# A change to a kernel

A Trainium2 kernel in Tile for eight cores. Each change is traced through the code before it is run; then its result is given, and at the end why.

## The inputs

From the reference program:

~~~python
kernel_name = 'mk_xattn_ffn_d1_seqx_r4_f7fc60'
~~~

The reference program's inputs, by name, type and shape, before any split over the cores:

~~~text
x: bfloat16 [4, 1024, 256]
ctx_768: bfloat16 [4, 154, 192]
L0_xattn_Wq: bfloat16 [256, 1024]
L0_xattn_Wk: bfloat16 [192, 1024]
L0_xattn_Wv: bfloat16 [192, 1024]
L0_xattn_Wo: bfloat16 [1024, 256]
L0_xattn_bo: bfloat16 [256]
L0_ffn_w_gate: bfloat16 [704, 256]
L0_ffn_w_up: bfloat16 [704, 256]
L0_ffn_w_down: bfloat16 [256, 704]
~~~

## The kernel

This version passes the check below.

~~~python
from concourse import mybir
import concourse.bass as bass
from concourse.masks import make_identity
from concourse.replica_groups import get_cc_xor_peer_info
F32 = mybir.dt.float32
BF = mybir.dt.bfloat16
U16 = mybir.dt.uint16
I32 = mybir.dt.int32
U32 = mybir.dt.uint32
ALU = mybir.AluOpType
ACT = mybir.ActivationFunctionType
AX = mybir.AxisListType
GROUP = [list(range(8))]
NA, NB, NC, W0, PM = 3, 3, 1, 6, "A"
QA, QB = 11.1 ** 0.5, 1.5 * 2.0 ** 25
OUT = (('s', 1), ('s', 0), ('w', 1), ('w', 0))
LATE = (2, 3)
ORDER = """
    st0 ctxT.p ve0 ctxT.a warm1 K1.p pw0 ap0 K2.p K2.d K1.a xT0.p xT0.d K1.d warm2 q02.p st1 K2.a ctxR q02.a q01.p
    q01.a q00.p w.0 K0.p ve1 q00.a w.1 K0.a VR0.p K3.p d01.p VR0.d w.2 e010.a e011.a w.3 q03.p V1.p pw1 K0.d K3.d
    d02.p V1.a ap1 w.4 warm1 V0.p e020.a q03.d e021.a w.5 d00.p w.6 r00.p V0.a e000.a K3.a xT1.p r01.p xT1.d q11.p
    e001.a r00.a q10.p q11.a av011.p VR1.p d03.p r01.a av011.a q12.p q10.d VR1.d e030.a w.7 q12.d av000.p e031.a
    r10.p av000.a q13.p w.8 w.9 av030.p d12.p r10.a q13.a av020.p e120.a av010.p av030.d av010.a w.10 av001.p
    av020.d d11.p ws.p av031.p e121.a e111.a e110.a r11.p av001.a av021.p d10.p nm0.r nm0 ws.d av031.a pt0.p
    av021.d r11.a pt0.d av110.p nm1.r av111.p av121.p e100.a e101.a nm1 d13.p av111.d pm0.p av110.d pt1.p e131.a
    av120.p av100.p wg.s e130.a av121.a bs0 av120.a pt1.d x10.d av101.p ba0 av130.p pm1.p av130.a av100.d av101.d
    nm2.r av131.p nm2 bs1 pt2.p av131.a ba1 x11.a ve20 pw20 nm3.r nm3 xn0.d gd.0 xn1.d pt2.a xc0.0 warm4 pt3.p
    pm2.p xc0.1 xc0.2 xc0.3 bs2 pt3.a xc0.4 gd.p gd.d xc0.5 ba2 xc0.6 xc0.7 pm3.p bs3 xc0.s xc0.8 ba3 ve21 x12.a
    wg.w warm4 xqT0.p pw21 xqT0.d warm1 g110.p g100.p x13.a g111.p xn3.d g110.a xn2.d g100.a g111.a g101.p g101.a
    IF warm2 g000.p g010.p g000.a xc1.0 xc1.1 xc1.2 hm1.d xc1.3g hc1.0 xc1.4 xc1.s g010.a xc1.5 g001.p hc1.1 xc1.6
    g001.a g011.p hc1.2 xc1.7 hc1.3 g011.a hm0.g xc1.8 hc1.4a hc0.0 warm9 xqT1.p xqT1.a warm2 g210.p hc1.5t hc1.6g
    hc0.1 g311.p g300.p g210.a g310.p g311.a g300.a g301.p hc0.2 hc1.s g310.a g301.a hc0.3 hc0.4 g201.p g201.a
    g211.p hc0.5 g211.a g200.p hc1.7 hc0.6 hc0.s hc0.7g g200.a hc0.8g hc1.8 hm3.d hm2.d ht1.p ht1.a hc3.0 hc2.0
    hc3.1 hc2.1 warm3 dn1.p hc3.2 ht0.p hc3.3g hc2.2 hc2.3 dn1.a os1 hc2.4 ht0.a hc3.s hc3.4a hc2.s warm3 dn0.p
    hc2.5 hc2.6 hc2.7 hc2.8 warm3 ht2.p hc3.5t dn0.a os0 hc3.6 ht2.d warm2 dn2.p dn2.a ow1 ow0 hc3.7 hc3.8 ht3.p
    ht3.d warm2 dn3.p dn3.d
"""
def input_shard_spec():
    eight = ("core_a", "core_b", "hbm")
    return {
        "x": (("core_a", "core_b"), "hbm", None),
        "ctx_768": (("core_a", "core_b"), None, None),
        "L0_ffn_w_gate": (eight, None),
        "L0_ffn_w_up": (eight, None),
        "L0_ffn_w_down": (eight, None),
    }
def kernel(tc, ins, outs):
    nc = tc.nc
    out = outs[0]
    x, ctx = ins["x"], ins["ctx_768"]
    Wq, Wk, Wv = ins["L0_xattn_Wq"], ins["L0_xattn_Wk"], ins["L0_xattn_Wv"]
    Wo, bo = ins["L0_xattn_Wo"], ins["L0_xattn_bo"]
    wg, wu, wd = ins["L0_ffn_w_gate"], ins["L0_ffn_w_up"], ins["L0_ffn_w_down"]
    T, MR = 4, 26
    E = mybir.EngineType
    EPS = 1e-5
    def bcast(ap, n):
        return ap.unsqueeze(len(ap.shape)).broadcast_to(list(ap.shape) + [n])
    with tc.sbuf_pool(name="const", bufs=1) as cp, tc.sbuf_pool(name="work", bufs=2) as wp, \
            tc.tile_pool(name="pd", bufs=NA, space=bass.MemoryType.PSUM) as pd, \
            tc.tile_pool(name="pq", bufs=NB, space=bass.MemoryType.PSUM) as pqa, \
            tc.tile_pool(name="pf", bufs=NC, space=bass.MemoryType.PSUM) as pf, \
            tc.tile_pool(name="pj", bufs=1, space=bass.MemoryType.PSUM) as pjp, \
            nc.allow_low_precision("bf16 working precision"):
        x_sb = cp.tile([128, T, 256], BF, name="x_sb")
        xv = x[0].rearrange("(t p) c -> p t c", p=128)
        ctx_a = cp.tile([128, 192], BF, name="ctx_a")
        ctx_b = cp.tile([MR, 192], BF, name="ctx_b")
        wk_sb = cp.tile([96, 2, 1024], BF, name="wk_sb")
        wq_sb = cp.tile([128, 2, 1024], BF, name="wq_sb")
        wv_sb = cp.tile([96, 2, 1024], BF, name="wv_sb")
        wo_sb = cp.tile([128, 8, 256], BF, name="wo_sb")
        wt = cp.tile([128, 704], BF, name="wt")
        bo_sb = cp.tile([1, 256], BF, name="bo_sb")
        junk = cp.tile([128, 512], BF, name="junk")
        nc.vector.memset(junk[:], 0.0)
        nc.vector.memset(wt[64:128, :], 0.0)
        nc.vector.memset(wt[0:64, 512:704], 0.0)
        nc.sync.dma_start(out=x_sb[:, 0:2], in_=xv[:, 0:2])
        nc.scalar.dma_start(out=ctx_a[:], in_=ctx[0, 0:128, :])
        nc.sync.dma_start(out=ctx_b[:], in_=ctx[0, 128:154, :])
        nc.scalar.dma_start(out=wk_sb[:], in_=Wk.rearrange("(k p) d -> p k d", p=96))
        nc.sync.dma_start(out=x_sb[:, 2:4], in_=xv[:, 2:4])
        nc.sync.dma_start(out=wq_sb[:], in_=Wq.rearrange("(k p) d -> p k d", p=128))
        nc.sync.dma_start(out=wt[0:88, 0:256], in_=wg[:, :])
        nc.sync.dma_start(out=wt[0:88, 256:512], in_=wu[:, :])
        nc.sync.dma_start(out=wt[96:128, :], in_=wd[:, :])
        nc.sync.dma_start(out=wv_sb[:], in_=Wv.rearrange("(k p) d -> p k d", p=96))
        wo_v = Wo.rearrange("(h c e) n -> e h c n", h=16, c=8)
        for e in range(8):
            nc.sync.dma_start(out=wo_sb[16 * e:16 * (e + 1)], in_=wo_v[e])
        nc.sync.dma_start(out=bo_sb[:], in_=bo[:].unsqueeze(0))
        ident = cp.tile([128, 128], BF, name="ident")
        make_identity(nc, ident[:])
        mhalf = cp.tile([128, 1], F32, name="mhalf")
        kR = cp.tile([128, 8, 64], BF, name="kR")
        ctxR = cp.tile([96, 2, 4, 32], BF, name="ctxR")
        vM = cp.tile([128, 16, 65], BF, name="vM")
        vR = cp.tile([128, 4, 4, 65], BF, name="vR")
        w_mine = cp.tile([128, 544], BF, name="w_mine")
        ones = cp.tile([128, 128], BF, name="ones")
        nc.vector.memset(mhalf[:], -0.5)
        nc.vector.memset(kR[:], 0.0)
        nc.vector.memset(ctxR[:], 0.0)
        nc.gpsimd.memset(w_mine[64:128, 512:544], 0.0)
        nc.gpsimd.memset(vR[:], 0.0)
        nc.gpsimd.memset(vM[:, :, 64:65], 1.0)
        for j in range(4):
            nc.gpsimd.memset(vR[32 * j:32 * j + MR, :, j, 64:65], 1.0)
        nc.gpsimd.memset(ones[:], 1.0)
        pj = pjp.tile([128, 512], F32, name="pj")
        ps = {}
        A = {}
        rings = {"A": (pd, "dd"), "B": (pqa, "qa"), "C": (pf, "ff")}
        def alloc(key, ring, shape, dt):
            pool, tag = rings[ring]
            ps[key] = pool.tile(shape, dt, name=tag)
            return ps[key]
        def atom(name):
            def reg(fn):
                A[name] = fn
                return fn
            return reg
        def warm(n):
            for _ in range(n):
                nc.tensor.matmul(pj[:], lhsT=junk[:, 0:128], rhs=junk[:], start=True, stop=True)
        def sb(name, shape, dt):
            return cp.tile(shape, dt, name=name)
        xnT = sb("xnT", [128, 2, 512], BF)
        xn1 = sb("xn1", [128, T, 256], BF)
        mv1 = sb("mv1", [128, T, 2], F32)
        st1 = sb("st1", [128, T, 6], F32)
        ve1 = sb("ve1", [128, T], F32)
        rs1 = sb("rs1", [128, T], F32)
        ctxT = sb("ctxT", [96, 2, 154], BF)
        kT = sb("kT", [128, 8, 128], BF)
        attn = sb("attn", [128, T, 1024], BF)
        qTa = sb("qT", [128, 8, 512], BF)
        etMa = sb("etM", [128, 16, 512], BF)
        etRa = sb("etR", [128, 4, 512], BF)
        qTs = [qTa[:, :, 256 * i:256 * (i + 1)] for i in range(2)]
        etMs = [etMa[:, :, 256 * i:256 * (i + 1)] for i in range(2)]
        etRs = [etRa[:, :, 256 * i:256 * (i + 1)] for i in range(2)]
        rall = sb("rall", [128, T, 16], BF)
        attnU = sb("attnU", [128, T, 65, 16], BF)
        aTs = sb("aT", [128, T, 8, 128], BF)
        x1s = sb("x1s", [128, T, 256], BF)
        o_mine = sb("o_mine", [128, T, 256], BF)
        xn2s = sb("xn2s", [128, T, 256], BF)
        xqs = sb("xqs", [128, T, 256], BF)
        xqTs = sb("xqTs", [128, T, 2, 128], BF)
        gua = sb("gu", [128, T, 2, 704], BF)
        gu = [[gua[:, t, w, :] for w in range(2)] for t in range(T)]
        hsa = sb("hh", [128, T, 704], BF)
        hs = [hsa[:, t, :] for t in range(T)]
        hqs = [sb(f"hq{t}", [128, 704], BF) for t in range(T)]
        hTs = [sb(f"hT{t}", [128, 6, 128], BF) for t in range(T)]
        st2 = sb("st2", [128, T, 6], F32)
        mv2 = sb("mv2", [128, T, 2], F32)
        ve2 = sb("ve2", [128, T], F32)
        rs2 = sb("rs2", [128, T], F32)
        nb2 = sb("nb2", [128, T], F32)
        w_all = sb("w_all", [128, 8, 544], BF)
        w_q = sb("w_q", [128, 704], BF)
        wb = wt[:].rearrange("p (b j) -> p b j", j=16)
        w_amax = sb("w_amax", [128, 44], F32)
        w_s = sb("w_s", [128, 44], F32)
        w_r = sb("w_r", [128, 44], F32)
        w_n = sb("w_n", [128, 704], F32)
        w_m = sb("w_m", [128, 704], F32)
        ok = [sb(f"ok{i}", [128, 64], F32) for i in range(2)]
        ok2 = sb("ok2", [128, 64], BF)
        cnt = sb("cnt", [1, 1], I32)
        warm(W0)
        @atom("ctxT.p")
        def _():
            tp = alloc("ctxT", "C", [128, 2, 256], BF)
            for k in range(2):
                nc.tensor.transpose(tp[0:96, k, 0:128], ctx_a[:, k * 96:(k + 1) * 96], ident[:])
                nc.tensor.transpose(tp[0:96, k, 128:154], ctx_b[:, k * 96:(k + 1) * 96], ident[0:MR, 0:MR])
        @atom("ctxT.a")
        def _():
            nc.scalar.copy(ctxT[:], ps["ctxT"][0:96, :, 0:154])
        @atom("ctxR")
        def _():
            for k in range(2):
                nc.vector.tensor_copy(ctxR[:, k, :, 0:MR], ctxT[:, k, 128:154].unsqueeze(1).broadcast_to([96, 4, MR]))
        def copy(eng, dst, src):
            (nc.scalar.copy if eng == "a" else nc.vector.tensor_copy)(dst, src)
        def def_half(hh):
            T2 = (2 * hh, 2 * hh + 1)
            hs2 = slice(2 * hh, 2 * hh + 2)
            @atom(f"st{hh}")
            def _():
                for t in T2:
                    nc.vector.bn_stats(st1[:, t, :], x_sb[:, t, :])
                for t in T2:
                    nc.vector.bn_aggr(mv1[:, t, :], st1[:, t, :])
            @atom(f"ve{hh}")
            def _():
                nc.vector.tensor_scalar(ve1[:, hs2], mv1[:, hs2, 1], EPS, None, op0=ALU.add)
            @atom(f"pw{hh}")
            def _():
                nc.gpsimd.tensor_tensor(rs1[:, hs2], ve1[:, hs2], mhalf[:].broadcast_to([128, 2]), op=ALU.pow)
            @atom(f"ap{hh}")
            def _():
                for t in T2:
                    nc.vector.tensor_scalar(xn1[:, t, :], x_sb[:, t, :], mv1[:, t, 0:1], rs1[:, t:t + 1],
                                            op0=ALU.subtract, op1=ALU.mult)
            @atom(f"xT{hh}.p")
            def _():
                tp = alloc(f"xT{hh}", "C", [128, 2, 2, 128], BF)
                for u, t in enumerate(T2):
                    for k in range(2):
                        nc.tensor.transpose(tp[:, k, u, :], xn1[:, t, k * 128:(k + 1) * 128], ident[:])
            @atom(f"xT{hh}.d")
            def _():
                nc.vector.tensor_copy(xnT[:, :, hh * 256:(hh + 1) * 256], ps[f"xT{hh}"][:].rearrange("p k u n -> p k (u n)"))
            def def_g(g):
                @atom(f"q{hh}{g}.p")
                def _():
                    pq = alloc(f"q{hh}{g}", "B", [128, 2, 256], F32)
                    for i in range(2):
                        c = g * 2 + i
                        for k in range(2):
                            nc.tensor.matmul(pq[:, i, :], lhsT=wq_sb[:, k, c * 128:(c + 1) * 128],
                                             rhs=xnT[:, k, hh * 256:(hh + 1) * 256], start=(k == 0), stop=(k == 1))
                for e in "ad":
                    @atom(f"q{hh}{g}.{e}")
                    def _(e=e):
                        copy(e, qTs[hh][:, g * 2:g * 2 + 2, :], ps[f"q{hh}{g}"][:])
                c = 2 * g
                @atom(f"d{hh}{g}.p")
                def _():
                    pdd = [alloc(f"d{hh}{g}{i}", "A", [128, 2, 256], F32) for i in range(2)]
                    for u in range(2):
                        for i in range(2):
                            nc.tensor.matmul(pdd[i][:, u, :], lhsT=kT[64 * i:64 * (i + 1), c + u, :],
                                             rhs=qTs[hh][64 * i:64 * (i + 1), c + u, :], start=True, stop=True)
                for i in range(2):
                    @atom(f"e{hh}{g}{i}.a")
                    def _(i=i):
                        nc.scalar.activation(etMs[hh][:, 2 * c + i:2 * c + i + 3:2, :], ps[f"d{hh}{g}{i}"][:], ACT.Exp, scale=0.125)
                for u in range(2):
                    @atom(f"av{hh}{g}{u}.p")
                    def _(u=u):
                        ts = slice(u * 128, (u + 1) * 128)
                        pa = alloc(f"av{hh}{g}{u}", "B", [128, 260], F32)
                        nc.tensor.matmul(pa[:], lhsT=etRs[hh][:, g, ts], rhs=vR[:, g].rearrange("p j d -> p (j d)"),
                                         start=True, stop=False, skip_group_check=True)
                        for j in range(4):
                            h = 4 * g + j
                            nc.tensor.matmul(pa[:, j * 65:(j + 1) * 65], lhsT=etMs[hh][:, h, ts], rhs=vM[:, h, :], start=False,
                                             stop=(j == 3), skip_group_check=True)
                    for e in "ad":
                        @atom(f"av{hh}{g}{u}.{e}")
                        def _(u=u, e=e):
                            copy(e, attnU[:, 2 * hh + u, :, 4 * g:4 * g + 4].rearrange("p d j -> p j d"),
                                 ps[f"av{hh}{g}{u}"][:].rearrange("p (j d) -> p j d", j=4))
            for g in range(4):
                def_g(g)
            for g2 in range(2):
                @atom(f"r{hh}{g2}.p")
                def _(g2=g2):
                    pr = alloc(f"r{hh}{g2}", "A", [128, 2, 256], F32)
                    for gi in range(2):
                        for i in range(2):
                            c = g2 * 4 + gi * 2 + i
                            nc.tensor.matmul(pr[64 * i:64 * (i + 1), gi, :], lhsT=kR[:, c, :], rhs=qTs[hh][:, c, :],
                                             start=True, stop=True)
                @atom(f"r{hh}{g2}.a")
                def _(g2=g2):
                    nc.scalar.activation(etRs[hh][:, g2 * 2:g2 * 2 + 2, :], ps[f"r{hh}{g2}"][:], ACT.Exp, scale=0.125)
            p = hh
            @atom(f"ve2{p}")
            def _():
                nc.vector.tensor_scalar(ve2[:, hs2], mv2[:, hs2, 1], EPS, None, op0=ALU.add)
            @atom(f"pw2{p}")
            def _():
                nc.gpsimd.tensor_tensor(rs2[:, hs2], ve2[:, hs2], mhalf[:].broadcast_to([128, 2]), op=ALU.pow)
            @atom(f"nb2{p}")
            def _():
                for t in T2:
                    nc.gpsimd.tensor_scalar(nb2[:, t:t + 1], mv2[:, t, 0:1], rs2[:, t:t + 1], -1.0, op0=ALU.mult, op1=ALU.mult)
            def_quant(f"xc{p}", xqs[:, hs2, :], xn2s[:, hs2, :], 2, 16)
            @atom(f"xqT{p}.p")
            def _():
                tpx = alloc(f"xqT{p}", "C", [128, 2, 2, 128], BF)
                for u, t in enumerate(T2):
                    for k in range(2):
                        nc.tensor.transpose(tpx[:, u, k, :], xqs[:, t, k * 128:(k + 1) * 128], ident[:])
            for e in "ad":
                @atom(f"xqT{p}.{e}")
                def _(e=e):
                    copy(e, xqTs[:, hs2], ps[f"xqT{p}"][:])
        def def_k(g):
            c0 = 2 * g
            @atom(f"K{g}.p")
            def _():
                pk = alloc(f"K{g}", "B", [128, 2, 256], F32)
                for c in (c0, c0 + 1):
                    for k in range(2):
                        nc.tensor.matmul(pk[:, c - c0, 0:154], lhsT=wk_sb[:, k, c * 128:(c + 1) * 128], rhs=ctxT[:, k, :],
                                         start=(k == 0), stop=(k == 1))
            @atom(f"K{g}.a")
            def _():
                nc.scalar.copy(kT[:, c0:c0 + 2, :], ps[f"K{g}"][:, :, 0:128])
            @atom(f"K{g}.d")
            def _():
                pk = ps[f"K{g}"]
                nc.vector.tensor_copy(kR[0:64, c0:c0 + 2, 0:MR], pk[0:64, :, 128:154])
                nc.vector.tensor_copy(kR[64:128, c0:c0 + 2, 32:32 + MR], pk[64:128, :, 128:154])
        for g in range(4):
            def_k(g)
        def def_v(hf):
            @atom(f"V{hf}.p")
            def _():
                pv = alloc(f"V{hf}", "C", [128, 512], F32)
                for k in range(2):
                    nc.tensor.matmul(pv[:], lhsT=ctxT[:, k, 0:128], rhs=wv_sb[:, k, hf * 512:(hf + 1) * 512],
                                     start=(k == 0), stop=(k == 1))
            for e in "ad":
                @atom(f"V{hf}.{e}")
                def _(e=e):
                    copy(e, vM[:, hf * 8:(hf + 1) * 8, 0:64], ps[f"V{hf}"][:].rearrange("p (h d) -> p h d", d=64))
            @atom(f"VR{hf}.p")
            def _():
                pv2 = alloc(f"VR{hf}", "C", [128, 512], F32)
                for k in range(2):
                    nc.tensor.matmul(pv2[:], lhsT=ctxR[:, k].rearrange("p j m -> p (j m)"),
                                     rhs=wv_sb[:, k, hf * 512:(hf + 1) * 512], start=(k == 0), stop=(k == 1))
            for e in "ad":
                @atom(f"VR{hf}.{e}")
                def _(e=e):
                    pv4 = ps[f"VR{hf}"][:].rearrange("p (g j d) -> p g j d", g=2, j=4)
                    for j in range(4):
                        copy(e, vR[32 * j:32 * (j + 1), hf * 2:hf * 2 + 2, j, 0:64], pv4[32 * j:32 * (j + 1), :, j, :])
        for hf in range(2):
            def_v(hf)
        def def_quant(nm, dst, src, nt, B):
            amax = sb(nm + "am", [128, nt, B], F32)
            s = sb(nm + "s", [128, nt, B], F32)
            sc = sb(nm + "sc", [128, nt, B], BF)
            r = sb(nm + "r", [128, nt, B], BF)
            n = sb(nm + "n", [128, nt, 16 * B], BF)
            m = sb(nm + "m", [128, nt, 16 * B], BF)
            v = lambda ap: ap.rearrange("p t (j b) -> p t j b", j=16)
            bj = lambda ap: ap.unsqueeze(2).broadcast_to([128, nt, 16, B])
            V = nc.vector
            A[nm + ".0"] = lambda: V.tensor_reduce(out=amax[:], in_=src.rearrange("p t (j b) -> p t b j", j=16), axis=AX.X,
                                                   op=ALU.max, apply_absolute_value=True)
            A[nm + ".1"] = lambda: V.tensor_scalar(s[:], amax[:], 1.0 / 6.0, 1e-12, op0=ALU.mult, op1=ALU.max)
            A[nm + ".s"] = lambda: nc.gpsimd.tensor_copy(sc[:], s[:])
            A[nm + ".2"] = lambda: V.reciprocal(r[:], s[:])
            A[nm + ".3"] = lambda V=V: V.tensor_tensor(v(n[:]), v(src), bj(r[:]), op=ALU.mult)
            A[nm + ".4"] = lambda: V.tensor_scalar(m[:].bitcast(U16), n[:].bitcast(U16), 0x7F80, None, op0=ALU.bitwise_and)
            A[nm + ".5"] = lambda: V.tensor_scalar(m[:], m[:], 1.0, 96.0, op0=ALU.max, op1=ALU.mult)
            A[nm + ".6"] = lambda V=V: V.tensor_tensor(n[:], n[:], m[:], op=ALU.add)
            A[nm + ".7"] = lambda V=V: V.tensor_tensor(n[:], n[:], m[:], op=ALU.subtract)
            A[nm + ".8"] = lambda V=V: V.tensor_tensor(v(dst), v(n[:]), bj(sc[:]), op=ALU.mult)
            tr = sb(nm + "tr", [128, nt, 16 * B], BF)
            def tree():
                for w in (8, 4, 2, 1):
                    V.tensor_tensor(tr[:, :, 0:w * B] if w > 1 else amax[:], tr[:, :, 0:w * B], tr[:, :, w * B:2 * w * B],
                                    op=ALU.max)
            A[nm + ".0a"] = lambda: nc.scalar.activation(tr[:], src, ACT.Abs)
            A[nm + ".0t"] = tree
            A[nm + ".4a"] = lambda: nc.scalar.activation(m[:], n[:], ACT.Square, scale=QA)
            A[nm + ".5t"] = lambda: V.tensor_scalar(m[:], m[:], QB + 80.0, QB, op0=ALU.add, op1=ALU.subtract)
            for k in "3678":
                A[f"{nm}.{k}g"] = lambda f=A[f"{nm}.{k}"]: f(nc.gpsimd)
        for hh in range(2):
            def_half(hh)
        def def_tile(t):
            @atom(f"nm{t}.r")
            def _():
                nc.vector.reciprocal(rall[:, t, :], attnU[:, t, 64, :])
            @atom(f"nm{t}")
            def _():
                nc.vector.tensor_tensor(attn[:, t, :].rearrange("p (d h) -> p d h", h=16), attnU[:, t, 0:64, :],
                                        rall[:, t, :].unsqueeze(1).broadcast_to([128, 64, 16]), op=ALU.mult)
            @atom(f"pt{t}.p")
            def _():
                tpa = alloc(f"pt{t}", "C", [128, 8, 128], BF)
                for c in range(8):
                    nc.tensor.transpose(tpa[:, c, :], attn[:, t, c * 128:(c + 1) * 128], ident[:])
            for e in "ad":
                @atom(f"pt{t}.{e}")
                def _(e=e):
                    copy(e, aTs[:, t], ps[f"pt{t}"][:])
            @atom(f"pm{t}.p")
            def _():
                po = alloc(f"pm{t}", PM, [128, 256], F32)
                nc.tensor.matmul(po[:], lhsT=ident[:], rhs=x_sb[:, t, :], start=True, stop=False)
                nc.tensor.matmul(po[:], lhsT=ones[0:1, :], rhs=bo_sb[:], start=False, stop=False)
                for c in range(8):
                    nc.tensor.matmul(po[:], lhsT=aTs[:, t, c, :], rhs=wo_sb[:, c, :], start=False, stop=(c == 7))
            @atom(f"bs{t}")
            def _():
                nc.vector.bn_stats(st2[:, t, :], ps[f"pm{t}"][:])
            @atom(f"ba{t}")
            def _():
                nc.vector.bn_aggr(mv2[:, t, :], st2[:, t, :])
            @atom(f"x1{t}.a")
            def _():
                nc.scalar.copy(x1s[:, t, :], ps[f"pm{t}"][:])
            @atom(f"xn{t}.a")
            def _():
                nc.scalar.activation(xn2s[:, t, :].rearrange("p (j b) -> p b j", j=16),
                                     x1s[:, t, :].rearrange("p (b j) -> p b j", j=16), ACT.Identity,
                                     scale=rs2[:, t:t + 1], bias=nb2[:, t:t + 1])
            @atom(f"xn{t}.d")
            def _():
                nc.vector.tensor_scalar(xn2s[:, t, :].rearrange("p (j b) -> p b j", j=16),
                                        x1s[:, t, :].rearrange("p (b j) -> p b j", j=16), mv2[:, t, 0:1], rs2[:, t:t + 1],
                                        op0=ALU.subtract, op1=ALU.mult)
            @atom(f"x1{t}.d")
            def _():
                nc.vector.tensor_copy(x1s[:, t, :], ps[f"pm{t}"][:])
            def def_gate(f, w):
                @atom(f"g{t}{f}{w}.p")
                def _():
                    pg = alloc(f"g{t}{f}{w}", "A", [128, 352], F32)
                    for k in range(2):
                        col = (w * 2 + k) * 88
                        nc.tensor.matmul(pg[:].rearrange("p (r i) -> p r i", r=4), lhsT=xqTs[:, t, k, :],
                                         rhs=w_all[:, f * 4:(f + 1) * 4, col:col + 88], start=(k == 0), stop=(k == 1))
                @atom(f"g{t}{f}{w}.a")
                def _():
                    nc.scalar.activation(gu[t][w].rearrange("p (j f b) -> p f b j", j=16, f=2)[:, f],
                                         ps[f"g{t}{f}{w}"][:].rearrange("p (b j) -> p b j", j=16),
                                         ACT.Silu if w == 0 else ACT.Identity)
            for f in range(2):
                for w in range(2):
                    def_gate(f, w)
            A[f"hm{t}.g"] = lambda: nc.gpsimd.tensor_tensor(hs[t], gu[t][0], gu[t][1], op=ALU.mult)
            A[f"hm{t}.d"] = lambda: nc.vector.tensor_tensor(hs[t], gu[t][0], gu[t][1], op=ALU.mult)
            def_quant(f"hc{t}", hqs[t][:].unsqueeze(1), hs[t].unsqueeze(1), 1, 44)
            @atom(f"ht{t}.p")
            def _():
                tph = alloc(f"ht{t}", "C", [128, 6, 128], BF)
                for c in range(6):
                    w = 128 if c < 5 else 64
                    nc.tensor.transpose(tph[0:w, c, :], hqs[t][:, c * 128:c * 128 + w], ident[:])
            for e in "ad":
                @atom(f"ht{t}.{e}")
                def _(e=e):
                    copy(e, hTs[t][:, 0:5, :], ps[f"ht{t}"][:, 0:5, :])
                    copy(e, hTs[t][0:64, 5, :], ps[f"ht{t}"][0:64, 5, :])
            @atom(f"dn{t}.p")
            def _():
                pw = alloc(f"dn{t}", "B", [128, 256], F32)
                res = f"dn{t}.a" in ORDER.split()
                for c in range(6):
                    w = 128 if c < 5 else 64
                    nc.tensor.matmul(pw[:].rearrange("p (r i) -> p r i", r=8), lhsT=hTs[t][0:w, c, :],
                                     rhs=w_all[0:w, :, 352 + c * 32:352 + (c + 1) * 32], start=(c == 0), stop=(c == 5 and not res))
                if res:
                    nc.tensor.matmul(pw[:], lhsT=ident[:], rhs=x1s[:, t, :], start=False, stop=True)
            @atom(f"dn{t}.a")
            def _():
                nc.scalar.copy(o_mine[:, t, :], ps[f"dn{t}"][:])
            @atom(f"dn{t}.d")
            def _():
                nc.vector.tensor_tensor(o_mine[:, t, :], ps[f"dn{t}"][:], x1s[:, t, :], op=ALU.add)
        for t in range(T):
            def_tile(t)
        A["w.0"] = lambda: nc.vector.tensor_reduce(out=w_amax[:], in_=wb, axis=AX.X, op=ALU.max, apply_absolute_value=True)
        A["w.1"] = lambda: nc.vector.tensor_scalar(w_s[:], w_amax[:], 1.0 / 6.0, 1e-12, op0=ALU.mult, op1=ALU.max)
        A["w.2"] = lambda: nc.vector.reciprocal(w_r[:], w_s[:])
        A["w.3"] = lambda: nc.vector.tensor_scalar(w_r[:], w_r[:], 1.0 - 2.0 ** -22, None, op0=ALU.mult)
        A["w.4"] = lambda: nc.gpsimd.tensor_tensor(w_n[:].rearrange("p (b j) -> p b j", j=16), wb, bcast(w_r[:], 16), op=ALU.mult)
        A["w.5"] = lambda: nc.vector.tensor_scalar(w_m[:].bitcast(U32), w_n[:].bitcast(U32), 0x7F800000, None, op0=ALU.bitwise_and)
        A["w.6"] = lambda: nc.vector.tensor_scalar(w_m[:], w_m[:], 1.0, 1.5 * 2.0 ** 22, op0=ALU.max, op1=ALU.mult)
        A["w.7"] = lambda: nc.gpsimd.tensor_tensor(w_n[:], w_n[:], w_m[:], op=ALU.add)
        A["w.8"] = lambda: nc.gpsimd.tensor_tensor(w_n[:], w_n[:], w_m[:], op=ALU.subtract)
        @atom("w.9")
        def _():
            nc.vector.tensor_tensor(
                w_q[0:88, 0:512].rearrange("p (w j b) -> p w b j", w=2, j=16),
                w_n[0:88, 0:512].rearrange("p (w b j) -> p w b j", w=2, j=16),
                bcast(w_s[0:88, 0:32].rearrange("p (w b) -> p w b", w=2), 16), op=ALU.mult)
        @atom("w.10")
        def _():
            nc.vector.tensor_tensor(
                w_q[96:128, :].rearrange("p (j b) -> p b j", j=16),
                w_n[96:128, :].rearrange("p (b j) -> p b j", j=16),
                bcast(w_s[96:128, :], 16), op=ALU.mult)
        @atom("ws.p")
        def _():
            tp = alloc("ws", "C", [128, 544], BF)
            for i in range(4):
                nc.tensor.transpose(tp[:, i * 88:(i + 1) * 88], w_q[0:88, i * 128:(i + 1) * 128], ident[0:88, 0:88])
            for i in range(6):
                w = 128 if i < 5 else 64
                nc.tensor.transpose(tp[0:w, 352 + i * 32:352 + (i + 1) * 32], w_q[96:128, i * 128:i * 128 + w],
                                    ident[96:128, 96:128])
        @atom("ws.d")
        def _():
            nc.vector.tensor_copy(w_mine[:, 0:512], ps["ws"][:, 0:512])
            nc.vector.tensor_copy(w_mine[0:64, 512:544], ps["ws"][0:64, 512:544])
        def wgather():
            with tc.collective(replica_groups=GROUP, shared_outs=[w_all[:]], sems=1) as cc:
                cc.remote_dma_broadcast_einops(w_all[:], w_mine[:], remote_sem=cc.sems[0], repeat="R p f -> S p R f")
                yield
                cc.wait_inc(cc.sems[0], 16, acquire=[w_all[:]])
                yield
            yield
        wgen = wgather()
        A["wg.s"] = lambda: next(wgen)
        A["wg.w"] = lambda: next(wgen) and None or next(wgen)
        @atom("gd.0")
        def _():
            rv = rall[:].rearrange("p t h -> p (t h)")
            nc.gpsimd.tensor_scalar(ok[0][:], rv, 1e-30, None, op0=ALU.is_gt)
            nc.gpsimd.tensor_scalar(ok[1][:], rv, 1e30, None, op0=ALU.is_lt)
            nc.gpsimd.tensor_tensor(ok2[:], ok[0][:], ok[1][:], op=ALU.mult)
        @atom("gd.p")
        def _():
            nc.tensor.matmul(alloc("gd", "C", [1, 64], F32)[:], lhsT=ones[:, 0:1], rhs=ok2[:], start=True, stop=True)
        @atom("gd.d")
        def _():
            nc.vector.tensor_reduce(out=cnt[:], in_=ps["gd"][:], axis=AX.X, op=ALU.add)
        f_er = sb("f_er", [128, 4, 4, 32], BF)
        nc.gpsimd.memset(f_er[:], 0.0)
        def redo_tile(t):
            t1 = bass.ds(t, 1)
            nc.vector.tensor_copy(f_q[:], qTa[:, :, bass.ds(t * 128, 128)])
            nc.vector.tensor_copy(f_x[:], x_sb[:, t1, :])
            for g in range(4):
                for j in range(4):
                    h = 4 * g + j
                    i, c = h % 2, h // 2
                    hp = slice(64 * i, 64 * (i + 1))
                    pdd = pd.tile([128, 160], F32, name="dd")
                    nc.tensor.matmul(pdd[:, 0:128], lhsT=f_q[hp, c, :], rhs=kT[hp, c, :], start=True, stop=True)
                    nc.tensor.matmul(pdd[:, 128:160], lhsT=f_q[hp, c, :], rhs=kR[hp, c, 32 * i:32 * i + 32],
                                     start=True, stop=True)
                    mx = wp.tile([128, 1], F32, name="f_mx")
                    nc.vector.tensor_reduce(out=mx[:], in_=pdd[:, 0:128 + MR], axis=AX.X, op=ALU.max)
                    nc.vector.tensor_scalar(mx[:], mx[:], -0.125, None, op0=ALU.mult)
                    em = wp.tile([128, 128], BF, name="f_em")
                    nc.scalar.activation(em[:], pdd[:, 0:128], ACT.Exp, scale=0.125, bias=mx[:])
                    nc.scalar.activation(f_er[:, g, j, 0:MR], pdd[:, 128:128 + MR], ACT.Exp, scale=0.125, bias=mx[:])
                    tp = pf.tile([128, 128], BF, name="ff")
                    nc.tensor.transpose(tp[:], em[:], ident[:])
                    nc.vector.tensor_copy(f_em[:, h, :], tp[:])
                tp = pf.tile([128, 128], BF, name="ff")
                nc.tensor.transpose(tp[:], f_er[:, g].rearrange("p j m -> p (j m)"), ident[:])
                nc.vector.tensor_copy(f_et[:, g, :], tp[:])
                pa = pqa.tile([128, 260], F32, name="qa")
                nc.tensor.matmul(pa[:], lhsT=f_et[:, g, :], rhs=vR[:, g].rearrange("p j d -> p (j d)"),
                                 start=True, stop=False, skip_group_check=True)
                for j in range(4):
                    h = 4 * g + j
                    nc.tensor.matmul(pa[:, j * 65:(j + 1) * 65], lhsT=f_em[:, h, :], rhs=vM[:, h, :], start=False,
                                     stop=(j == 3), skip_group_check=True)
                nc.scalar.copy(f_au[:, :, 4 * g:4 * g + 4].rearrange("p d j -> p j d"), pa[:].rearrange("p (j d) -> p j d", j=4))
            f_r = wp.tile([128, 16], BF, name="f_r")
            nc.vector.reciprocal(f_r[:], f_au[:, 64, :])
            nc.vector.tensor_tensor(f_at[:].rearrange("p (d h) -> p d h", h=16), f_au[:, 0:64, :],
                                    f_r[:].unsqueeze(1).broadcast_to([128, 64, 16]), op=ALU.mult)
            nc.vector.tensor_copy(attn[:, t1, :], f_at[:].unsqueeze(1))
            tpa = pf.tile([128, 1, 8, 128], BF, name="ff")
            for c in range(8):
                nc.tensor.transpose(tpa[:, 0, c, :], f_at[:, c * 128:(c + 1) * 128], ident[:])
            nc.scalar.copy(f_aT[:], tpa[:, 0])
            po = pd.tile([128, 1, 256], F32, name="dd")
            nc.tensor.matmul(po[:, 0], lhsT=ident[:], rhs=f_x[:, 0, :], start=True, stop=False)
            nc.tensor.matmul(po[:, 0], lhsT=ones[0:1, :], rhs=bo_sb[:], start=False, stop=False)
            for c in range(8):
                nc.tensor.matmul(po[:, 0], lhsT=f_aT[:, c, :], rhs=wo_sb[:, c, :],
                                 start=False, stop=(c == 7))
            nc.vector.tensor_copy(x1s[:, t1, :], po[:])
            f_st = wp.tile([128, 6], F32, name="f_st")
            f_mv = wp.tile([128, 2], F32, name="f_mv")
            f_rs = wp.tile([128, 1], F32, name="f_rs")
            nc.vector.bn_stats(f_st[:], po[:, 0])
            nc.vector.bn_aggr(f_mv[:], f_st[:])
            nc.vector.tensor_copy(mv2[:, t1, :], f_mv[:].unsqueeze(1))
            nc.vector.tensor_scalar(f_rs[:], f_mv[:, 1:2], EPS, None, op0=ALU.add)
            nc.gpsimd.tensor_tensor(f_rs[:], f_rs[:], mhalf[:], op=ALU.pow)
            nc.vector.tensor_copy(rs2[:, t1], f_rs[:])
            nc.gpsimd.tensor_scalar(f_mv[:, 0:1], f_mv[:, 0:1], f_rs[:], -1.0, op0=ALU.mult, op1=ALU.mult)
            nc.vector.tensor_copy(nb2[:, t1], f_mv[:, 0:1])
            nc.scalar.activation(f_xn[:, 0].rearrange("p (j b) -> p b j", j=16), po[:, 0].rearrange("p (b j) -> p b j", j=16),
                                 ACT.Identity, scale=f_rs[:], bias=f_mv[:, 0:1])
            nc.vector.tensor_copy(xn2s[:, t1, :], f_xn[:])
            for k in [f"f_xc.{k}" for k in ("0", "1", "s", "2", "3", "4", "5", "6", "7", "8")]:
                A[k]()
            tpx = pf.tile([128, 1, 2, 128], BF, name="ff")
            for k in range(2):
                nc.tensor.transpose(tpx[:, 0, k, :], f_xq[:, 0, k * 128:(k + 1) * 128], ident[:])
            nc.vector.tensor_copy(f_xqT[:], tpx[:, 0])
            nc.vector.tensor_copy(xqTs[:, t1], f_xqT[:].unsqueeze(1))
            for f in range(2):
                for w in range(2):
                    pg = pd.tile([128, 352], F32, name="dd")
                    for k in range(2):
                        col = (w * 2 + k) * 88
                        nc.tensor.matmul(pg[:].rearrange("p (r i) -> p r i", r=4), lhsT=f_xqT[:, k, :],
                                         rhs=w_all[:, f * 4:(f + 1) * 4, col:col + 88], start=(k == 0), stop=(k == 1))
                    nc.scalar.activation(f_gu[:, w].rearrange("p (j f b) -> p f b j", j=16, f=2)[:, f],
                                         pg[:].rearrange("p (b j) -> p b j", j=16), ACT.Silu if w == 0 else ACT.Identity)
            nc.vector.tensor_copy(gua[:, t1], f_gu[:].unsqueeze(1))
            nc.vector.tensor_tensor(hsa[:, t1], f_gu[:, 0].unsqueeze(1), f_gu[:, 1].unsqueeze(1), op=ALU.mult)
        f_xqT = sb("f_xqT", [128, 2, 128], BF)
        f_gu = sb("f_gu", [128, 2, 704], BF)
        f_q = sb("f_q", [128, 8, 128], BF)
        f_x = sb("f_x", [128, 1, 256], BF)
        f_em = sb("f_em", [128, 16, 128], BF)
        f_et = sb("f_et", [128, 4, 128], BF)
        f_au = sb("f_au", [128, 65, 16], BF)
        f_at = sb("f_at", [128, 1024], BF)
        f_aT = sb("f_aT", [128, 8, 128], BF)
        f_xn = sb("f_xn", [128, 1, 256], BF)
        f_xq = sb("f_xq", [128, 1, 256], BF)
        def_quant("f_xc", f_xq[:], f_xn[:], 1, 16)
        ov = out[:, :, :].flatten().rearrange("(r t p c) -> t p r c", r=8, t=T, p=128)
        o_pc = [sb(f"o_all{i}", [128, 8, 1, 256], BF) for i in range(T)]
        def outgen():
            with tc.collective(replica_groups=GROUP, shared_outs=[o[:] for o in o_pc], sems=2 * T) as cc:
                for kind, i in OUT:
                    n = 2 if kind in "SW" else 1
                    for h in range(n):
                        hp = slice(128 // n * h, 128 // n * (h + 1))
                        sem = cc.sems[i + T * h]
                        if kind in "sS":
                            cc.remote_dma_broadcast_einops(o_pc[i][hp], o_mine[hp, i:i + 1, :], remote_sem=sem,
                                                           repeat="R p t f -> S p R t f")
                        else:
                            cc.wait_inc(sem, 16, acquire=[o_pc[i][hp]])
                            nc.sync.dma_start(out=ov[i][hp], in_=o_pc[i][hp, :, 0])
                    yield
                root = [get_cc_xor_peer_info(r, r).peer_dma_mask.bit_count() for r in range(8)]
                for arm in tc.SwitchCoreId([E.Pool, E.SP], n=128):
                    rank = arm.logical % 8
                    to = get_cc_xor_peer_info(arm.logical, rank, node_id_4=arm.node_id_4)
                    for t in LATE:
                        cc.remote_dma(o_pc[t][:, rank], o_mine[:, t:t + 1, :], remote_sem=cc.sems[t], pid=to.peer_pid,
                                      routing_id=to.peer_routing_id, dma_engine_mask=to.peer_dma_mask)
                    if rank == 0:
                        for t in LATE:
                            cc.wait_inc(cc.sems[t], sum(root), acquire=[o_pc[t][:]])
                            nc.sync.dma_start(out=ov[t], in_=o_pc[t][:, :, 0])
            yield
        ogen = outgen()
        for kind, i in OUT:
            A[f"o{kind}{i}"] = lambda: next(ogen)
        def run(name):
            if name.startswith("warm"):
                warm(int(name[4:]))
            else:
                A[name]()
        with tc.manual_schedule(engines={E.PE, E.Activation, E.DVE, E.Pool}):
            names = ORDER.split()
            at = names.index("IF")
            for name in names[:at]:
                run(name)
            with tc.If(nc.values_load(cnt[:], engines=[E.PE, E.Activation, E.DVE, E.Pool, E.SP], min_val=0, max_val=8192) < 8192,
                       preferred_fallthrough_block=None):
                with tc.For_i(0, T) as t:
                    redo_tile(t)
            for name in names[at + 1:]:
                run(name)
            next(ogen)
~~~

## The check

Each version is built for the chip and then run in the instruction-level simulator with its race detector on. The run must end, and the outputs must be finite and agree with the reference within bounds. A version can fail by a data race, a semaphore race, a deadlock, NaN or inf, wrong values, a read of memory that it has not written, or a refusal by the build. The simulator fills memory that was never written with NaN and refuses most reads of bytes that still belong to an earlier tile. Tile gives a tile its slot at its first write; tiles of one tag take their slots in the order in which the code first writes them, while other ready work may be reordered; a deadlock over slots is found when the kernel is built.

## Change 1, to the kernel above

~~~diff
--- before.py
+++ after.py
@@ -13,8 +13,7 @@
 GROUP = [list(range(8))]
 NA, NB, NC, W0, PM = 3, 3, 1, 6, "A"
 QA, QB = 11.1 ** 0.5, 1.5 * 2.0 ** 25
-OUT = (('s', 1), ('s', 0), ('w', 1), ('w', 0))
-LATE = (2, 3)
+OUT = (1, 0, 2, 3)
 ORDER = """
     st0 ctxT.p ve0 ctxT.a warm1 K1.p pw0 ap0 K2.p K2.d K1.a xT0.p xT0.d K1.d warm2 q02.p st1 K2.a ctxR q02.a q01.p
     q01.a q00.p w.0 K0.p ve1 q00.a w.1 K0.a VR0.p K3.p d01.p VR0.d w.2 e010.a e011.a w.3 q03.p V1.p pw1 K0.d K3.d
@@ -32,8 +31,8 @@
     hc0.1 g311.p g300.p g210.a g310.p g311.a g300.a g301.p hc0.2 hc1.s g310.a g301.a hc0.3 hc0.4 g201.p g201.a
     g211.p hc0.5 g211.a g200.p hc1.7 hc0.6 hc0.s hc0.7g g200.a hc0.8g hc1.8 hm3.d hm2.d ht1.p ht1.a hc3.0 hc2.0
     hc3.1 hc2.1 warm3 dn1.p hc3.2 ht0.p hc3.3g hc2.2 hc2.3 dn1.a os1 hc2.4 ht0.a hc3.s hc3.4a hc2.s warm3 dn0.p
-    hc2.5 hc2.6 hc2.7 hc2.8 warm3 ht2.p hc3.5t dn0.a os0 hc3.6 ht2.d warm2 dn2.p dn2.a ow1 ow0 hc3.7 hc3.8 ht3.p
-    ht3.d warm2 dn3.p dn3.d
+    hc2.5 hc2.6 hc2.7 hc2.8 warm3 ht2.p hc3.5t dn0.a os0 hc3.6 ht2.d warm2 dn2.p dn2.a hc3.7 hc3.8 ht3.p ht3.d
+    warm2 dn3.p dn3.d
 """
 def input_shard_spec():
     eight = ("core_a", "core_b", "hbm")
@@ -619,34 +618,26 @@
         ov = out[:, :, :].flatten().rearrange("(r t p c) -> t p r c", r=8, t=T, p=128)
         o_pc = [sb(f"o_all{i}", [128, 8, 1, 256], BF) for i in range(T)]
         def outgen():
-            with tc.collective(replica_groups=GROUP, shared_outs=[o[:] for o in o_pc], sems=2 * T) as cc:
-                for kind, i in OUT:
-                    n = 2 if kind in "SW" else 1
-                    for h in range(n):
-                        hp = slice(128 // n * h, 128 // n * (h + 1))
-                        sem = cc.sems[i + T * h]
-                        if kind in "sS":
-                            cc.remote_dma_broadcast_einops(o_pc[i][hp], o_mine[hp, i:i + 1, :], remote_sem=sem,
-                                                           repeat="R p t f -> S p R t f")
-                        else:
-                            cc.wait_inc(sem, 16, acquire=[o_pc[i][hp]])
-                            nc.sync.dma_start(out=ov[i][hp], in_=o_pc[i][hp, :, 0])
+            with tc.collective(replica_groups=GROUP, shared_outs=[o[:] for o in o_pc], sems=T) as cc:
+                for t in OUT[:2]:
+                    cc.remote_dma_broadcast_einops(o_pc[t][:], o_mine[:, t:t + 1, :], remote_sem=cc.sems[t],
+                                                   repeat="R p t f -> S p R t f")
                     yield
-                root = [get_cc_xor_peer_info(r, r).peer_dma_mask.bit_count() for r in range(8)]
+                peers = [get_cc_xor_peer_info(r, r).peer_dma_mask.bit_count() for r in range(8)]
                 for arm in tc.SwitchCoreId([E.Pool, E.SP], n=128):
                     rank = arm.logical % 8
                     to = get_cc_xor_peer_info(arm.logical, rank, node_id_4=arm.node_id_4)
-                    for t in LATE:
+                    for t in OUT[2:]:
                         cc.remote_dma(o_pc[t][:, rank], o_mine[:, t:t + 1, :], remote_sem=cc.sems[t], pid=to.peer_pid,
                                       routing_id=to.peer_routing_id, dma_engine_mask=to.peer_dma_mask)
                     if rank == 0:
-                        for t in LATE:
-                            cc.wait_inc(cc.sems[t], sum(root), acquire=[o_pc[t][:]])
+                        for t in OUT:
+                            cc.wait_inc(cc.sems[t], 16 if t in OUT[:2] else sum(peers), acquire=[o_pc[t][:]])
                             nc.sync.dma_start(out=ov[t], in_=o_pc[t][:, :, 0])
             yield
         ogen = outgen()
-        for kind, i in OUT:
-            A[f"o{kind}{i}"] = lambda: next(ogen)
+        for t in OUT[:2]:
+            A[f"os{t}"] = lambda: next(ogen)
         def run(name):
             if name.startswith("warm"):
                 warm(int(name[4:]))
~~~

### Trace

1. The diff, hunk by hunk.
 - `OUT` becomes the plain tuple `(1, 0, 2, 3)`, and `LATE` goes.
 - `ORDER` loses `ow1 ow0`; the rest of the line is only rewrapped.
 - `outgen` asks for `sems=T` (4) instead of `2 * T` (8). It still broadcasts tiles 1 and 0 into `o_pc[t]`, now over all 128 partitions. It drops the `wait_inc(sem, 16, ...)` and the `nc.sync.dma_start` that ran on every core, and puts the waits and stores for all four tiles under `if rank == 0`. `root` is renamed `peers`.
 - The registration loop now makes only `os1` and `os0`.
 - No pool tag, PSUM bank or SBUF tile changes.

2. Generator trips. Does each `next(ogen)` still stop where the schedule expects?
 - `os1` opens the collective, broadcasts tile 1 and stops at the first yield.
 - `os0` broadcasts tile 0 and stops at the second.
 - The last `next(ogen)`, after the loop over `names[at + 1:]`, runs the switch, leaves the `with` and stops at the outer `yield`.
 - That makes three calls against three yields. The old text had four yields plus the outer one, against four atoms plus the last call.
 - No `ow` name remains in `ORDER`, so `A[name]()` finds every key.

3. Producers before sends.
 - `dn1.a` writes `o_mine[:, 1, :]` and stands before `os1`; `dn0.a` stands before `os0`.
 - `dn2.a` and `dn3.d` stand before the final call, which sends tiles 2 and 3.
 - Each send reads written bytes under the same name, and Tile tracks those local reads.

4. Shapes and indices.
 - In the old code `n` was 1 for kinds `s` and `w`, so `hp` was `slice(0, 128)` and `sem` was `cc.sems[i]`. `o_pc[t][:]` and `cc.sems[t]` name the same ranges and the same semaphore numbers 1 and 0.
 - Indices 4 to 7 belonged to `h = 1`, which was never reached, so four semaphores cover 0 to 3.
 - `ov[t]` against `o_pc[t][:, :, 0]` is the form already used for tiles 2 and 3, with shape 128 × 8 × 256.

5. Root counts.
 - On rank 0 the loop takes t = 1 with 16, t = 0 with 16, then t = 2 and t = 3 with `sum(peers)`.
 - The 16 is the count the removed wait used for the same broadcast. Tiles 2 and 3 keep the sum of the DMA mask bits over eight senders.
 - Each tile has its own semaphore, so a tile 0 increment cannot fill the tile 1 wait.
 - The root's stores follow their acquires, so the bytes it reads have landed.

6. Could the moved waits make a cycle?
 - On the root, the sends of tiles 2 and 3 are issued before its waits.
 - Every other core's broadcasts and sends depend on its own compute and on the earlier `w_all` gather.
 - No sender waits for the root's wait, so no cycle is visible.

7. Does the output lose rows?
 - The passing code stores tiles 2 and 3 under `rank == 0` only. Its check therefore cannot need those tiles from another core's store.
 - The root's `o_pc[1]` and `o_pc[0]` hold all eight ranks' blocks, as before. Rank 0 writes all four values of `ov[t]`, so its output is complete.

8. What happens to the broadcasts on ranks 1 to 7?
 - `remote_dma_broadcast_einops(o_pc[t][:], ..., remote_sem=cc.sems[t], repeat="R p t f -> S p R t f")` still sends to every core S. Each core's `cc.sems[1]` and `cc.sems[0]` should therefore each receive 16; the removed every-core wait for 16 confirms that count.
 - On rank 3, for example, the arm issues two `remote_dma` sends to the root and skips the `if`. Nothing on rank 3 waits for sems 1 or 0, and nothing acquires `o_pc[1]` or `o_pc[0]`.
 - The old code held `cc.wait_inc(sem, 16, acquire=[o_pc[i][hp]])` on every core, outside any rank test. The removed block takes this receipt with it on seven cores.

9. Does the old handling of tiles 2 and 3 excuse this?
 - There, `to` is the peer that core `arm.logical` reaches by the XOR with its own rank, which is core 0. The count `sum(root)` adds one contribution per rank at the root.
 - Non-root cores receive nothing on sems 2 and 3, so their missing wait leaves no increment outstanding.
 - Tiles 1 and 0 are different: seven cores receive increments and data that none of them waits for.

10. Is some other line ordering those arrivals before the collective's end on rank 3?
 - After the arm, the `with` closes.
 - The sender's progress is no evidence. The Trainium skill's DMA page says that only the full completion count shows that data has landed, and that DMA engines finish independently.
 - A slow rank 5 may broadcast tile 0 after rank 3 has passed its own sends. Rank 3's arm has no `wait_inc` for that broadcast.
 - Remote increments on rank 3's sems 1 and 0 are therefore unordered with whatever release or clear follows there, and the remote writes into `o_pc` are unordered with its end.
 - The body of the collective's exit is not printed. A wait there for the full count of these arrivals could order them, but no printed line shows one.

11. Neighbours on the queues. In the root's arm, four wait-and-store pairs sit on SP one after another. The removed stores of tiles 1 and 0 were not read by anything later, so no local dependency goes with them.

12. Weighing. Generator order, counts, shapes, root reads and values all hold. What stands open is the unconsumed broadcast on seven cores: 16 increments on each of two semaphores without a wait, not ordered with the end of their use. The likeliest first failure is a semaphore race report at those semaphores; the same arrivals as a data race on `o_pc` come second. A pass remains possible if the unseen exit waits for these arrivals. The forecast is a semaphore race.

Verdict before the run: it fails with a semaphore race (chance of passing: 33 in 100).

### Result

The version failed with a semaphore race.

~~~text
concourse.bass_interp.WorkerRaceCondition: Worker process crashed during simulation: 2 (exit code 1), 3 (exit code 1), 4 (exit code 1), 5 (exit code 1), 6 (exit code 1), 7 (exit code 1), 8 (exit code 1)
Worker 2 raised bass_rust.SemaphoreRace: SP (I-4808) waits for semaphore $102 collective_1_88 >= 16, which counts Pool (I-2768) (incremented it to 18), but core 1 (I-1324), which incremented it to 2, is not ordered after it: on hardware it may land before the wait and be what the wait sees instead.
(The other workers' errors are in this exception's `raised`, and on stderr.)
~~~

## Trying a fix

Worker 2's SP waits for `$102 collective_1_88 >= 16` and counts Pool's increment to 18, while core 1's increment to 2 is unordered. Step 8 names the broadcasts that have no `wait_inc` on seven cores, but misses how a wait arises. Change 1 moved the announcement of 16 for tiles 1 and 0 under `if rank == 0:`. Other arms announce 0, so the join pads them by 16: Pool's step to 18 is likely this pad upon one sender's 2. The eight senders still add 16 there, giving 32 in all, so pad and arrivals can each satisfy the wait. The message does not say which tile owns $102; both share the slip. Every arm must announce 16 for both, leaving only stores to rank 0. Tiles 2 and 3 arrive only at the root, so their pads meet no arrivals.

~~~diff
--- before.py
+++ after.py
@@ -631,7 +631,8 @@
                         cc.remote_dma(o_pc[t][:, rank], o_mine[:, t:t + 1, :], remote_sem=cc.sems[t], pid=to.peer_pid,
                                       routing_id=to.peer_routing_id, dma_engine_mask=to.peer_dma_mask)
-                    if rank == 0:
-                        for t in OUT:
+                    for t in OUT:
+                        if rank == 0 or t in OUT[:2]:
                             cc.wait_inc(cc.sems[t], 16 if t in OUT[:2] else sum(peers), acquire=[o_pc[t][:]])
+                        if rank == 0:
                             nc.sync.dma_start(out=ov[t], in_=o_pc[t][:, :, 0])
             yield
~~~

All arms now announce 16 for tiles 1 and 0, so the join has nothing to pad there, and the wait at the kernel's end counts exactly the eight senders' 2 each. The root arm is unchanged. Tiles 2 and 3 keep a pad on seven cores that receive nothing for them, as in the passing kernel. The remaining risk is an announcement without a reader inside seven arms, or a fault hidden behind the first one; it weighs little. Chance of passing: 90 in 100.

The patched version passed the check.

The patched version passes; no run was made on a chip. It cures the fault: every core announces the 16 it receives for tiles 1 and 0, while the stores stay with rank 0. Of the change, only the move of these two announcements under `if rank == 0:` is taken back. "Every arm must announce 16" is too strict: one announcement on all cores ahead of the switch would also do. No other printed slot needs mending, as the pads for tiles 2 and 3 meet no arrivals.

## Why change 1 failed

The rule comes from the tools' settled facts: arms that announce different totals on one slot are padded at the join up to the largest. In the first kernel, `ow1` and `ow0` announced the counts for tiles 1 and 0 on all cores outside the switch, so no arm had a share to make up on those two slots.

No non-root core reads `o_pc`, and the root's counts are right.

The trace in hindsight. The forecast was right, but the cause was only half reached. Steps 8 and 9 decided it: unmatched broadcast counts on seven cores, and none on slots 2 and 3. Step 8's "Nothing on rank 3 waits for sems 1 or 0" is false for the kind of core that failed: SP waits there. Step 12's "16 increments on each of two semaphores without a wait" is false in its last words, since a wait exists; the 16 is the sum of 2 from each of eight senders. Step 9's "increments and data that none of them waits for" is false in the same way: every announced count, the padded one included, is waited for by the end of the kernel, though the pad can meet that wait. Step 1's "now over all 128 partitions" names no change, as step 4 shows: `n` was 1 before. Step 10 rested on the unprinted exit and missed the join's pad. The data race on `o_pc` named second does not appear in the message shown.

To carry over. When a `cc.wait_inc` moves into one arm of a core switch, check whether other cores still receive remote increments on that slot: the join pads their arms to the largest total, and the pad competes with the real increments.
